# A change to a kernel

A Trainium2 kernel in raw Bass. Each change is traced through the code before it is run; then its result is given, and at the end why.

## The inputs

From the reference program:

~~~python
kernel_name = 'mk_cond_resid_d4_seqx_r4_27de65'
~~~

The reference program's inputs, by name, type and shape:

~~~text
x: float32 [8, 256, 1024]
condB_codebook: float32 [8]
itok_B_0_7: int32 [8]
itok_B_0_23: int32 [8]
itok_B_0_15: int32 [8]
L0_cond_weight: float32 [1024, 1024]
L0_cond_scale_log: float32 [1024, 8, 1]
L0_cond_lora_A: float32 [64, 1024]
L0_cond_lora_B: float32 [1024, 64]
L1_cond_W: float32 [1024, 1024]
L1_cond_Wr: float32 [8, 1024]
L1_cond_A: float32 [8, 16, 1024]
L1_cond_B: float32 [8, 1024, 16]
L2_cond_W: float32 [1024, 1024]
L2_cond_b: float32 [1024]
L2_cond_lora_As: float32 [32, 1024, 16]
L2_cond_lora_Bs: float32 [32, 16, 1024]
L3_cond_weight: float32 [16, 1024, 1024]
~~~

## The kernel

This version passes the check below.

~~~python
from contextlib import ExitStack
import concourse.bass as bass
from concourse import mybir
F32 = mybir.dt.float32
F32R = mybir.dt.float32r
I32 = mybir.dt.int32
ALU = mybir.AluOpType
ACT = mybir.ActivationFunctionType
AX_X = mybir.AxisListType.X
P = 128
D = 1024
KT = D // P
NB = 8
TB = 256
TG = 512
G = NB * TB // TG
NE = 8
R1 = 16
ER = NE * R1
R0 = 64
R2 = 16
NL = 8
U0 = D
UE = U0 + NB * R2
A0 = UE + R2
UO = A0 + ER + NE
EW = UO + R2
TW = ER + NE + R2
S1W = (UE - 0) // 3
S2W = 436
assert 3 * S1W == UE and 3 * S2W >= UO and 3 * S2W <= EW and S1W + P <= 512
RAW = 4
TILES = [("bcat", 0)]
for _k in range(KT):
    TILES += [("w2", _k), ("w1", _k)]
TILES += [("as", 0), ("a", 0)]
TILES += [("w1", KT + _k) for _k in range(2 * KT)]
LEVELS = NL - 1
BEATS = KT * LEVELS
def phase1_plan():
    plan, beat = [], 0
    def beats(n):
        nonlocal beat
        out = [("beat", b) for b in range(beat, min(beat + n, BEATS + LEVELS))]
        beat += len(out)
        return out
    for n, (kind, t) in enumerate(TILES):
        if kind == "w1" and t % KT == 1 and t > KT:
            plan += [("evac", t // KT - 1)]
        plan += [("split", n)]
        if kind == "w1":
            plan += beats(1 if t < KT else 2)
    plan += beats(4) + [("evac", 2)]
    plan += beats(BEATS + LEVELS)
    return plan + [("evac", q) for q in (3, 4, 5)]
def chunk(q):
    return (0, q * S1W, S1W) if q < 3 else (1, (q - 3) * S2W, S2W)
def build(nc, x, cb, lang, id2, id3, w0, scale_log, lora_a, lora_bt, w1, wrt, at, bcat,
          w2t, b, las, lbs, w3t, y):
    plan = phase1_plan()
    with ExitStack() as ctx:
        def sb(name, shape, dt):
            return ctx.enter_context(nc.sbuf_tensor(name, shape, dt))
        def sem(name):
            return ctx.enter_context(nc.semaphore(name))
        e_hi = sb("e_hi", [P, KT, EW], F32R)
        e_lo = sb("e_lo", [P, KT, EW], F32R)
        with ExitStack() as early:
            w0_n = early.enter_context(nc.sbuf_tensor("w0_n", [P, KT, D], F32))
            w0_delta = early.enter_context(nc.sbuf_tensor("w0_delta", [P, KT, D], F32))
        w0_hi = sb("w0_hi", [P, KT, D], F32R)
        w0_lo = sb("w0_lo", [P, KT, D], F32R)
        ring_hi = sb("ring_hi", [P, 4, 512], F32R)
        ring_lo = sb("ring_lo", [P, 4, 512], F32R)
        raw = sb("raw", [P, RAW, D], F32)
        xraw = sb("xraw", [P, 2, D], F32)
        tmp = sb("tmp", [P, 6, 512], F32)
        bc_hi = sb("bc_hi", [P, D], F32R)
        bc_lo = sb("bc_lo", [P, D], F32R)
        br_hi = sb("br_hi", [P, UE], F32R)
        br_lo = sb("br_lo", [P, UE], F32R)
        br_now_hi = sb("br_now_hi", [P, 2, R2], F32R)
        br_now_lo = sb("br_now_lo", [P, 2, R2], F32R)
        h2_k = sb("h2_k", [96, TG], F32R)
        h2_tok = sb("h2_tok", [P, 4, 2 * R2], F32)
        g_tok = sb("g_tok", [P, 4, ER], F32)
        ident = sb("ident", [P, P], F32)
        wr_raw = sb("wr_raw", [P, KT, NE], F32)
        bias_col = sb("bias_col", [P, KT], F32)
        scl = sb("scl", [P, KT, NE], F32)
        rscl = sb("rscl", [P, KT, NE], F32)
        cbt = sb("cbt", [P, 6, NL], F32)
        cbs = sb("cbs", [P, 4], F32)
        thr = sb("thr", [P, NL], F32)
        dif = sb("dif", [P, NL], F32)
        iota_i = sb("iota_i", [P, NE], I32)
        iota_f = sb("iota_f", [P, NE], F32)
        lang_i = sb("lang_i", [P, NB], I32)
        lang_f = sb("lang_f", [P, NB], F32)
        lbias = sb("lbias", [P, NB, NE], F32)
        ids_sb = sb("ids_sb", [1, 2, NB], I32)
        lg = sb("lg", [P, 4, NE], F32)
        mx = sb("mx", [P, 4, 4], F32)
        gw = sb("gw", [P, 6, 4], F32)
        oh = sb("oh", [P, 3, 4, NE], F32)
        ps = ctx.enter_context(nc.psum_tensor("ps", [P, 8, 512], F32))
        x_hi = w0_hi[:, 0:4, :].rearrange("p a (c t) -> p (a c) t", t=TG)
        x_lo = w0_lo[:, 0:4, :].rearrange("p a (c t) -> p (a c) t", t=TG)
        x3_hi = w0_hi[:, 4:8, :].rearrange("p a (c t) -> p (a c) t", t=TG)
        x3_lo = w0_lo[:, 4:8, :].rearrange("p a (c t) -> p (a c) t", t=TG)
        gt_hi, gt_lo = bc_hi[:, 0:TG], bc_lo[:, 0:TG]
        bs_half = [bc_hi[0:96, TG:D], bc_lo[0:96, TG:D]]
        bs_raw = tmp[0:96, 4:6, :].rearrange("p a c -> p (a c)")
        acc = [tmp[:, 0:2, :], xraw[:, 0, :].rearrange("p (h c) -> p h c", h=2)]
        lvl = [tmp[:, 2:4, :], xraw[:, 1, :].rearrange("p (h c) -> p h c", h=2)]
        s_small = sem("s_small")
        s_ids = sem("s_ids")
        s_lora = sem("s_lora")
        lora_hi = sem("lora_hi")
        lora_lo = sem("lora_lo")
        s_w0t = [sem(f"s_w0_{t}") for t in range(KT)]
        s_raw = [sem(f"s_raw{i}") for i in range(RAW)]
        diag_done = sem("diag_done")
        hi_done = sem("hi_done")
        lo_done = sem("lo_done")
        lo_pool = sem("lo_pool")
        delta_mm = sem("delta_mm")
        delta_out = sem("delta_out")
        w1_used = sem("w1_used")
        bank_done = sem("bank_done")
        ev_hi = sem("ev_hi")
        ev_lo = sem("ev_lo")
        n_done = sem("n_done")
        q_acc = sem("q_acc")
        q_add = sem("q_add")
        q_ste = sem("q_ste")
        q_scaled = sem("q_scaled")
        q_diag = sem("q_diag")
        q_hi = sem("q_hi")
        q_lo = sem("q_lo")
        s_exp = sem("s_exp")
        s_set = sem("s_set")
        s_ident = sem("s_ident")
        s_iota = sem("s_iota")
        s_zero = sem("s_zero")
        s_x = [sem(f"s_x{i}") for i in range(2)]
        s_w3 = [sem(f"s_w3_{i}") for i in range(RAW)]
        s_bs = sem("s_bs")
        x_hi_done = sem("x_hi_done")
        x_lo_done = sem("x_lo_done")
        x_used = sem("x_used")
        w3_diag = sem("w3_diag")
        w3_hi = sem("w3_hi")
        w3_lo = sem("w3_lo")
        ring_free = sem("ring_free")
        now_ready = sem("now_ready")
        bs_hi1 = sem("bs_hi1")
        bs_done = sem("bs_done")
        t_done = sem("t_done")
        gate = sem("gate")
        e_exp = sem("e_exp")
        g_done = sem("g_done")
        gt_mm = sem("gt_mm")
        gt_hi_done = sem("gt_hi_done")
        gt_done = sem("gt_done")
        h2_mm = sem("h2_mm")
        h2_tok_done = sem("h2_tok_done")
        h2t_mm = sem("h2t_mm")
        h2_hi_done = sem("h2_hi_done")
        h2_done = sem("h2_done")
        x3_mm = sem("x3_mm")
        x3_hi_done = sem("x3_hi_done")
        x3_done = sem("x3_done")
        y_mm = sem("y_mm")
        y_free = sem("y_free")
        y_out = [sem(f"y_out{i}") for i in range(4)]
        block = ctx.enter_context(nc.Block())
        def raw_use(n):
            return n % RAW, 16 * (n // RAW + 1)
        as_n = TILES.index(("as", 0))
        def as_extra(n):
            return 16 * (NB - 1) if n >= as_n and n % RAW == as_n % RAW else 0
        def hi_count(n):
            return n + 1 + (n > TILES.index(("a", 0)))
        def diag_count(n):
            return sum(TILES[i][0] in ("w1", "w2") for i in range(n + 1))
        def by_pool(n):
            return TILES[n][0] == "w1" and TILES[n][1] >= KT
        def lo_of(n):
            return (lo_pool if by_pool(n) else lo_done), sum(by_pool(i) == by_pool(n) for i in range(n + 1))
        stack_b, stack_a, stack_al = br_hi[:, 0:D], br_lo[:, 0:D], e_lo[:, KT - 1, 0:D]
        SET_RSCL, SET_END = 1, 23
        Y_BANKS = [[3, 4, 5, 6], [0, 2, 1, 7]]
        X_CREDIT, W3_CREDIT, BS_CREDIT, Y_CREDIT = 2, 2 * RAW, 2, 16
        GATE_STEPS, GATE_DV = 21, 14
        @block.sync
        def _(sp):
            sp.dma_start(ids_sb[0:1, 0, :], id2.rearrange("(o n) -> o n", o=1)).then_inc(s_ids, 16)
            sp.dma_start(ids_sb[0:1, 1, :], id3.rearrange("(o n) -> o n", o=1)).then_inc(s_ids, 16)
            def small(dst, src):
                sp.dma_start(dst, src).then_inc(s_small, 16)
            def load_raw(n):
                kind, t = TILES[n]
                slot, _ = raw_use(n)
                if n >= RAW:
                    sp.wait_ge(*lo_of(n - RAW))
                k = t % KT
                if kind == "as":
                    for i in range(NB):
                        a = sp.value_load(ids_sb[0:1, 0, i:i + 1], min_val=0, max_val=las.shape[0] - 1)
                        sp.dma_start(raw[:, slot, i * P:(i + 1) * P],
                                     las[bass.ds(a, 1)].rearrange("a p c -> p (a c)")).then_inc(s_raw[slot], 16)
                else:
                    src = {"bcat": bcat, "a": at}.get(kind)
                    if src is None:
                        src = (w1 if kind == "w1" else w2t)[k * P:(k + 1) * P, :]
                    sp.dma_start(raw[:, slot, :], src).then_inc(s_raw[slot], 16)
            def load_w0(t):
                sp.dma_start(w0_n[:, t, :], w0[t * P:(t + 1) * P, :]).then_inc(s_w0t[t], 16)
            for half in (slice(0, R0), slice(R0, P)):
                sp.dma_start(xraw[half, 0, :], lora_bt).then_inc(s_lora, 16)
                sp.dma_start(xraw[half, 1, :], lora_a).then_inc(s_lora, 16)
            for n in range(RAW):
                load_raw(n)
            small(scl[:, :, :], scale_log)
            small(cbt[:, 0, :], cb.rearrange("(o n) -> o n", o=1).to_broadcast([P, NL]))
            small(lang_i[:, :], lang.rearrange("(o n) -> o n", o=1).to_broadcast([P, NB]))
            small(wr_raw[:, :, :], wrt)
            small(bias_col[:, :], b)
            load_w0(0)
            sp.wait_ge(s_ids, 32)
            w0_at = 1
            for n in range(RAW, len(TILES)):
                load_raw(n)
                if TILES[n][0] == "w1" and TILES[n][1] % 2 == 0 and w0_at < KT:
                    load_w0(w0_at)
                    w0_at += 1
            def load_x(g, i):
                sp.wait_ge(x_lo_done, 4 * g + i + 1)
                sp.dma_start(xraw[:, i % 2, :], x[bass.ds(g, 1), :, i * D:(i + 1) * D]
                             .rearrange("g p c -> p (g c)")).then_inc(s_x[i % 2], 16)
            def load_w3(g, j, k):
                slot = k % RAW
                a = sp.value_load(ids_sb[0:1, 1, bass.ds(2 * g + j, 1)], min_val=0,
                                  max_val=w3t.shape[0] - 1)
                sp.wait_ge(w3_lo, 2 * (16 * g + 8 * j + k + 1))
                sp.dma_start(raw[:, slot, :], w3t[bass.ds(a, 1), k * P:(k + 1) * P, :]
                             .rearrange("a p c -> p (a c)")).then_inc(s_w3[slot], 16)
            def load_bs(g):
                for j in range(2):
                    a = sp.value_load(ids_sb[0:1, 0, bass.ds(2 * g + j, 1)], min_val=0,
                                      max_val=lbs.shape[0] - 1)
                    sp.wait_ge(bs_done, 2 * (g + 1))
                    for c in range(3):
                        sp.dma_start(bs_raw[32 * c + R2 * j:32 * c + R2 * (j + 1), :],
                                     lbs[bass.ds(a, 1)].rearrange("a r c -> (a r) c")).then_inc(s_bs, 16)
            def group(g, last):
                load_bs(g)
                for k in range(KT):
                    load_w3(g, 0, k)
                if not last:
                    for i in range(4):
                        load_x(g + 1, i)
                for k in range(KT):
                    load_w3(g, 1, k)
            for i in range(4):
                load_x(0, i)
            with sp.Fori(0, G - 1) as g:
                group(g, False)
            group(G - 1, True)
        @block.gpsimd
        def _(pool):
            pool.memset(ident[:, :], 0.0).then_inc(s_ident, 1)
            pool.iota(iota_i[:, :], pattern=[[1, NE]], base=0, channel_multiplier=0).then_inc(s_iota, 1)
            pool.wait_ge(s_ident, 1)
            pool.affine_select(out=ident[:, :], in_=ident[:, :], compare_op=ALU.not_equal, fill=1.0, base=0,
                               pattern=[[-1, P]], channel_multiplier=1).then_inc(s_ident, 1)
            pool.memset(e_hi[:, :, UE:A0].bitcast(F32), 0.0).then_inc(s_zero, 1)
            pool.memset(e_lo[:, :, UE:A0].bitcast(F32), 0.0).then_inc(s_zero, 1)
            pool.memset(e_hi[:, :, UO:EW].bitcast(F32), 0.0).then_inc(s_zero, 1)
            pool.memset(e_lo[:, :, UO:EW].bitcast(F32), 0.0).then_inc(s_zero, 1)
            pool.memset(h2_tok[:, :, :], 0.0).then_inc(s_zero, 1)
            pool.wait_ge(s_ident, 2)
            def add_identity(n):
                kind, t = TILES[n]
                slot, landed = raw_use(n)
                d = raw[:, slot, (t % KT) * P:(t % KT + 1) * P]
                pool.wait_ge(s_raw[slot], landed + as_extra(n))
                pool.tensor_tensor(d, d, ident[:, :], ALU.add).then_inc(diag_done, 1)
            def split_lo(n):
                t = TILES[n][1]
                sl = slice(2 * (t % 2), 2 * (t % 2) + 2)
                pool.wait_ge(hi_done, hi_count(n))
                pool.tensor_tensor(ring_lo[:, sl, :], raw[:, n % RAW, :].rearrange("p (h c) -> p h c", h=2),
                                   ring_hi[:, sl, :].bitcast(F32), ALU.subtract).then_inc(lo_pool, 1)
            def make_n(j):
                if j == 0:
                    pool.wait_ge(s_set, SET_RSCL)
                pool.wait_ge(s_w0t[j], 16)
                pool.wait_ge(delta_out, 2 * (j + 1))
                pool.tensor_tensor(w0_n[:, j, :], w0_n[:, j, :], w0_delta[:, j, :], ALU.add).then_inc(n_done, 1)
                pool.wait_ge(n_done, 2 * j + 1)
                v = w0_n[:, j, :].rearrange("p (g c) -> p g c", g=NE)
                pool.tensor_tensor(v, v, rscl[:, j, :].unsqueeze(2).to_broadcast([P, NE, P]),
                                   ALU.mult).then_inc(n_done, 1)
            def ste(j):
                for h in range(2):
                    a, nn = lvl[j % 2][:, h, :], w0_n[:, j, h * 512:(h + 1) * 512]
                    pool.wait_ge(q_add, 14 * j + 12 + h + 1)
                    pool.tensor_tensor(a, a, nn, ALU.subtract).then_inc(q_ste, 1)
                    pool.wait_ge(q_ste, 4 * j + 2 * h + 1)
                    pool.tensor_tensor(a, a, nn, ALU.add).then_inc(q_ste, 1)
            def w0_identity(j):
                h, c = j * P // 512, j * P % 512
                d = acc[j % 2][:, h, c:c + P]
                pool.wait_ge(q_scaled, 2 * (j + 1))
                pool.tensor_tensor(d, d, ident[:, :], ALU.add).then_inc(q_diag, 1)
            make_n(0)
            for kind, n in plan:
                if kind == "split" and TILES[n][0] in ("w1", "w2"):
                    add_identity(n)
                    if by_pool(n):
                        split_lo(n)
                if kind == "beat":
                    j, level = divmod(n, LEVELS)
                    if level == 0 and j > 0:
                        ste(j - 1)
                    if level == 1 and j + 1 < KT:
                        make_n(j + 1)
                    if level == 2 and j > 0:
                        w0_identity(j - 1)
            def now(g):
                pool.wait_ge(h2_mm, g)
                for j, at_col in ((0, UE), (1, UO)):
                    cols = bass.ds(U0 + R2 * j + 2 * R2 * g, R2)
                    pool.tensor_copy(e_hi[:, :, at_col:at_col + R2], e_hi[:, :, cols]).then_inc(now_ready, 1)
                    pool.tensor_copy(e_lo[:, :, at_col:at_col + R2], e_lo[:, :, cols]).then_inc(now_ready, 1)
                    pool.tensor_copy(br_now_hi[:, j, :], br_hi[:, cols]).then_inc(now_ready, 1)
                    pool.tensor_copy(br_now_lo[:, j, :], br_lo[:, cols]).then_inc(now_ready, 1)
            def w3_identity(g, j, k):
                slot = k % RAW
                d = raw[:, slot, k * P:(k + 1) * P]
                pool.wait_ge(s_w3[slot], 16 * (4 * g + 2 * j + k // RAW + 1))
                pool.tensor_tensor(d, d, ident[:, :], ALU.add).then_inc(w3_diag, 1)
            def group(g, last):
                for j in range(2):
                    for k in range(KT):
                        w3_identity(g, j, k)
                        if j == 0 and k == 5 and not last:
                            now(g + 1)
            pool.wait_ge(ev_lo, 6 * KT)
            now(0)
            with pool.Fori(0, G - 1) as g:
                group(g, False)
            group(G - 1, True)
        @block.scalar
        def _(act):
            act.wait_ge(s_lora, 64)
            act.activation(stack_b, xraw[:, 0, :], ACT.Copy).then_inc(lora_hi, 1)
            act.activation(stack_a, xraw[:, 1, :], ACT.Copy).then_inc(lora_hi, 1)
            act.wait_ge(s_small, 16 * 5)
            act.activation(scl[:, :, :], scl[:, :, :], ACT.Exp).then_inc(s_exp, 1)
            for i in range(2 * KT):
                j, h = divmod(i, 2)
                act.wait_ge(delta_mm, i + 1)
                act.activation(w0_delta[:, j, h * 512:(h + 1) * 512], ps[:, i % 8, :], ACT.Copy,
                               scale=0.5).then_inc(delta_out, 1)
            def split_hi(n):
                kind, t = TILES[n]
                slot, landed = raw_use(n)
                src = raw[:, slot, :]
                act.wait_ge(s_raw[slot], landed + as_extra(n))
                if kind in ("w1", "w2"):
                    act.wait_ge(diag_done, diag_count(n))
                if kind == "w1":
                    if t >= 2:
                        q_old, k_old = divmod(t - 2, KT)
                        if k_old == KT - 1:
                            act.wait_ge(bank_done, KT * (q_old + 1))
                        else:
                            act.wait_ge(w1_used, (KT - 1) * q_old + k_old + 1)
                    dst = ring_hi[:, 2 * (t % 2):2 * (t % 2) + 2, :]
                    src = src.rearrange("p (h c) -> p h c", h=2)
                elif kind == "w2":
                    dst = e_hi[:, t, 0:D]
                elif kind == "bcat":
                    dst = bc_hi[:, :]
                elif kind == "as":
                    dst = e_hi[:, :, U0:UE].rearrange("p k (b r) -> p k b r", b=NB)
                    src = src.rearrange("p (b k r) -> p k b r", b=NB, k=KT)
                elif kind == "a":
                    dst = e_hi[:, :, A0:A0 + ER]
                    src = src.rearrange("p (k c) -> p k c", k=KT)
                act.activation(dst, src, ACT.Copy).then_inc(hi_done, 1)
                if kind == "a":
                    act.activation(e_hi[:, :, A0 + ER:UO], wr_raw[:, :, :], ACT.Copy).then_inc(hi_done, 1)
            def beat(b):
                j, level = divmod(b, LEVELS)
                if j < KT:
                    for h in range(2):
                        if level > 0:
                            act.wait_ge(q_acc, 14 * j + 2 * (level - 1) + h + 1)
                            act.activation(lvl[j % 2][:, h, :], acc[j % 2][:, h, :], ACT.Identity,
                                           bias=dif[:, LEVELS - 1 - level:LEVELS - level]).then_inc(q_add, 1)
                if level == 0 and j > 0:
                    for h in range(2):
                        act.wait_ge(q_acc, 14 * (j - 1) + 2 * (LEVELS - 1) + h + 1)
                        act.activation(lvl[(j - 1) % 2][:, h, :], acc[(j - 1) % 2][:, h, :], ACT.Identity,
                                       bias=cbt[:, 1, 0:1]).then_inc(q_add, 1)
                if level == 4 and j > 0:
                    act.wait_ge(q_diag, j)
                    act.activation(w0_hi[:, j - 1, :].rearrange("p (h c) -> p h c", h=2),
                                   acc[(j - 1) % 2][:, :, :], ACT.Copy).then_inc(q_hi, 1)
            def evac(q):
                step, c0, w = chunk(q)
                for m in range(KT):
                    act.wait_ge(bank_done, KT * q + m + 1)
                    ins = act.activation(e_hi[:, m, c0:c0 + w], ps[:, m, 0:w], ACT.Copy)
                    if step == 0 and m < 3:
                        ins.then_inc(ev_hi, 1)
                        ins = act.activation(br_hi[:, c0 + m * P:c0 + (m + 1) * P], ps[:, m, w:w + P], ACT.Copy)
                    ins.then_inc(ev_hi, 1)
            act.wait_ge(s_set, SET_END)
            for kind, n in plan:
                if kind == "split":
                    split_hi(n)
                elif kind == "beat":
                    beat(n)
                else:
                    evac(n)
            def split_x(g, i):
                act.wait_ge(s_x[i % 2], 16 * (2 * g + i // 2 + 1))
                act.activation(x_hi[:, 2 * i:2 * i + 2, :], xraw[:, i % 2, :].rearrange("p (c t) -> p c t", c=2),
                               ACT.Copy).then_inc(x_hi_done, 1)
            def split_w3(g, j, k):
                act.wait_ge(w3_diag, 16 * g + 8 * j + k + 1)
                for h in range(2):
                    old = 2 * k + h - 4
                    done = (2 * KT - 2) * (2 * g + j)
                    if old >= 0:
                        act.wait_ge(ring_free, done + (2 * KT - 2) + old + 1)
                    elif old < -2:
                        act.wait_ge(ring_free, done + (2 * KT - 2) + old + 3)
                    else:
                        act.wait_ge(y_mm, 4 * (2 * g + j) + 2 * (old + 3))
                    act.activation(ring_hi[:, (2 * k + h) % 4, :], raw[:, k % RAW, h * 512:(h + 1) * 512],
                                   ACT.Copy).then_inc(w3_hi, 1)
            def y_evac(g, j):
                for i in range(4):
                    n = 8 * g + 4 * j + i
                    h, t = divmod(i, 2)
                    act.wait_ge(y_mm, 4 + n + 1)
                    act.wait_ge(y_out[i], Y_CREDIT + 16 * (2 * g + j))
                    act.activation(tmp[:, i, :], ps[:, Y_BANKS[j][2 * t + h], :], ACT.Copy).then_inc(y_free, 1)
                    act.wait_ge(y_free, KT + n + 1)
                    act.dma_start(y[bass.ds(4 * g + 2 * j + t, 1), :, h * 512:(h + 1) * 512]
                                  .rearrange("t p c -> p (t c)"), tmp[:, i, :]).then_inc(y_out[i], 16)
            def group(g, last):
                split_w3(g, 0, 0)
                split_w3(g, 0, 1)
                act.wait_ge(gate, GATE_STEPS * g + GATE_DV)
                act.activation(gw[:, 1, :], gw[:, 0, :], ACT.Exp).then_inc(e_exp, 1)
                act.wait_ge(s_bs, 96 * (g + 1))
                act.wait_ge(t_done, g + 1)
                for h in range(2):
                    act.activation(bs_half[h], bs_raw[:, h * 512:(h + 1) * 512], ACT.Copy).then_inc(bs_hi1, 1)
                act.wait_ge(gt_mm, g + 1)
                act.activation(gt_hi, ps[:, 7, :], ACT.Copy).then_inc(gt_hi_done, 1)
                act.wait_ge(h2_mm, g + 1)
                for j in range(2):
                    src = ps[:, 5 + j, 0:2 * TW].rearrange("p (t c) -> p t c", t=2)
                    src = src[:, :, 0:R2] if j == 0 else src[:, :, TW - R2:TW]
                    act.activation(h2_tok[:, 2 * j:2 * j + 2, R2 * j:R2 * (j + 1)], src, ACT.Copy,
                                   scale=2.0).then_inc(h2_tok_done, 1)
                act.wait_ge(h2t_mm, g + 1)
                act.activation(h2_k[0:32, :], ps[0:32, 7, :], ACT.Copy).then_inc(h2_hi_done, 1)
                act.activation(h2_k[32:64, :], ps[0:32, 7, :], ACT.Copy).then_inc(h2_hi_done, 1)
                for m in range(KT):
                    act.wait_ge(x3_mm, KT * g + m + 1)
                    act.activation(x3_hi[:, m, :], ps[:, m % 5, :], ACT.Identity,
                                   bias=bias_col[:, m:m + 1]).then_inc(x3_hi_done, 1)
                for k in range(2, KT):
                    split_w3(g, 0, k)
                    if k >= 4 and not last:
                        if k == 4:
                            act.wait_ge(x_used, g + 1)
                        split_x(g + 1, k - 4)
                split_w3(g, 1, 0)
                split_w3(g, 1, 1)
                y_evac(g, 0)
                for k in range(2, KT):
                    split_w3(g, 1, k)
                y_evac(g, 1)
            act.sem_inc(y_free, KT)
            for i in range(4):
                act.sem_inc(y_out[i], Y_CREDIT)
            for i in range(4):
                split_x(0, i)
            with act.Fori(0, G - 1) as g:
                group(g, False)
            group(G - 1, True)
            for i in range(4):
                act.wait_ge(y_out[i], Y_CREDIT + 16 * 2 * G)
        @block.vector
        def _(dve):
            steps = [0]
            def link(ins):
                steps[0] += 1
                ins.then_inc(s_set, 1)
                dve.wait_ge(s_set, steps[0])
            def minus(out, whole, hi):
                return dve.tensor_tensor(out, whole, hi.bitcast(F32), ALU.subtract)
            dve.memset(stack_al[R0:P, :].bitcast(F32), 0.0).then_inc(lora_lo, 1)
            dve.wait_ge(lora_hi, 1)
            minus(stack_b[R0:P, :], xraw[R0:P, 0, :], stack_b[R0:P, :]).then_inc(lora_lo, 1)
            dve.wait_ge(lora_hi, 2)
            minus(stack_al[0:R0, :], xraw[0:R0, 1, :], stack_a[0:R0, :]).then_inc(lora_lo, 1)
            dve.wait_ge(s_exp, 1)
            link(dve.reciprocal(rscl[:, :, :], scl[:, :, :]))
            raw_cb, cbn, neg, t = cbt[:, 0, :], cbt[:, 1, :], cbt[:, 2, :], cbt[:, 3, 0:LEVELS]
            link(dve.tensor_scalar(neg, raw_cb, -1.0, None, ALU.mult))
            link(dve.tensor_tensor(neg, neg, raw_cb, ALU.max))
            link(dve.tensor_reduce(cbs[:, 0:1], neg, AX_X, ALU.max))
            link(dve.tensor_scalar(cbs[:, 1:2], cbs[:, 0:1], 1e-8, None, ALU.max))
            link(dve.reciprocal(cbs[:, 2:3], cbs[:, 1:2]))
            link(dve.tensor_scalar(cbn, raw_cb, cbs[:, 2:3], None, ALU.mult))
            link(dve.tensor_tensor(t, cbn[:, 0:LEVELS], cbn[:, 1:NL], ALU.add))
            link(dve.tensor_scalar(t, t, 0.5, None, ALU.mult))
            def s(i):
                return thr[:, i:i + 1]
            def tt(i):
                return cbt[:, 3, i:i + 1]
            link(dve.tensor_copy(s(3), tt(3)))
            link(dve.tensor_tensor(s(1), tt(1), s(3), ALU.min))
            link(dve.tensor_tensor(s(5), tt(5), s(3), ALU.max))
            link(dve.tensor_tensor(s(0), tt(0), s(1), ALU.min))
            link(dve.tensor_tensor(s(6), tt(6), s(5), ALU.max))
            link(dve.tensor_tensor(s(2), tt(2), s(3), ALU.min))
            link(dve.tensor_tensor(s(2), s(2), s(1), ALU.max))
            link(dve.tensor_tensor(s(4), tt(4), s(3), ALU.max))
            link(dve.tensor_tensor(s(4), s(4), s(5), ALU.min))
            link(dve.tensor_tensor(dif[:, 0:LEVELS], cbn[:, 1:NL], cbn[:, 0:LEVELS], ALU.subtract))
            dve.wait_ge(s_iota, 1)
            link(dve.tensor_copy(iota_f[:, :], iota_i[:, :]))
            link(dve.tensor_copy(lang_f[:, :], lang_i[:, :]))
            link(dve.tensor_tensor(lbias[:, :, :], iota_f[:, :].unsqueeze(1).to_broadcast([P, NB, NE]),
                                   lang_f[:, :].unsqueeze(2).to_broadcast([P, NB, NE]), ALU.is_equal))
            link(dve.tensor_scalar(lbias[:, :, :], lbias[:, :, :], 5.0, None, ALU.mult))
            assert steps[0] == SET_END, steps[0]
            def split_lo(n):
                kind, t = TILES[n]
                slot, _ = raw_use(n)
                src = raw[:, slot, :]
                dve.wait_ge(hi_done, hi_count(n))
                if kind == "w1":
                    a, b_ = ring_lo, ring_hi
                    sl = slice(2 * (t % 2), 2 * (t % 2) + 2)
                    ins = minus(a[:, sl, :], src.rearrange("p (h c) -> p h c", h=2), b_[:, sl, :])
                elif kind == "w2":
                    if t == KT - 1:
                        dve.wait_ge(delta_mm, 2 * KT)
                    ins = minus(e_lo[:, t, 0:D], src, e_hi[:, t, 0:D])
                elif kind == "bcat":
                    ins = minus(bc_lo[:, :], src, bc_hi[:, :])
                elif kind == "as":
                    ins = minus(e_lo[:, :, U0:UE].rearrange("p k (b r) -> p k b r", b=NB),
                                src.rearrange("p (b k r) -> p k b r", b=NB, k=KT),
                                e_hi[:, :, U0:UE].rearrange("p k (b r) -> p k b r", b=NB))
                elif kind == "a":
                    ins = minus(e_lo[:, :, A0:A0 + ER], src.rearrange("p (k c) -> p k c", k=KT),
                                e_hi[:, :, A0:A0 + ER])
                ins.then_inc(lo_done, 1)
                if kind == "a":
                    dve.wait_ge(hi_done, hi_count(n) + 1)
                    minus(e_lo[:, :, A0 + ER:UO], wr_raw[:, :, :], e_hi[:, :, A0 + ER:UO]).then_inc(s_zero, 1)
            def beat(b):
                j, level = divmod(b, LEVELS)
                if j < KT:
                    for h in range(2):
                        nn = w0_n[:, j, h * 512:(h + 1) * 512]
                        a, l = acc[j % 2][:, h, :], lvl[j % 2][:, h, :]
                        k = LEVELS - 1 - level
                        if level == 0:
                            dve.wait_ge(n_done, 2 * (j + 1))
                            if j >= 2:
                                dve.wait_ge(q_lo, j - 1)
                            ins = dve.tensor_scalar(a, nn, s(k), dif[:, k:k + 1], ALU.is_gt, ALU.mult)
                        else:
                            dve.wait_ge(q_add, 14 * j + 2 * (level - 1) + h + 1)
                            ins = dve.scalar_tensor_tensor(out=a, in0=nn, scalar=s(k), in1=l,
                                                           op0=ALU.is_gt, op1=ALU.mult)
                        ins.then_inc(q_acc, 1)
                if level == 1 and j > 0:
                    p = j - 1
                    for h in range(2):
                        dve.wait_ge(q_ste, 4 * p + 2 * (h + 1))
                        for c in range(4):
                            cols = slice(c * P, (c + 1) * P)
                            ins = dve.scalar_tensor_tensor(
                                out=acc[p % 2][:, h, cols], in0=lvl[p % 2][:, h, cols],
                                scalar=scl[:, p, 4 * h + c:4 * h + c + 1],
                                in1=w0_delta[:, p, h * 512 + c * P:h * 512 + (c + 1) * P],
                                op0=ALU.mult, op1=ALU.add)
                        ins.then_inc(q_scaled, 1)
                if level == 5 and j > 0:
                    p = j - 1
                    dve.wait_ge(q_hi, j)
                    v = w0_hi[:, p, :].rearrange("p (h c) -> p h c", h=2)
                    minus(w0_lo[:, p, :].rearrange("p (h c) -> p h c", h=2), acc[p % 2][:, :, :],
                          v).then_inc(q_lo, 1)
            def evac(q):
                step, c0, w = chunk(q)
                for m in range(KT):
                    extra = 3 if step else min(m, 3)
                    base = (KT + 3) * min(q, 3) + KT * max(q - 3, 0)
                    brs = step == 0 and m < 3
                    dve.wait_ge(ev_hi, base + m + 1 + (min(m, 3) if step == 0 else 0) + (1 if brs else 0))
                    ins = minus(e_lo[:, m, c0:c0 + w], ps[:, m, 0:w], e_hi[:, m, c0:c0 + w])
                    if brs:
                        cols = slice(c0 + m * P, c0 + (m + 1) * P)
                        ins = minus(br_lo[:, cols], ps[:, m, w:w + P], br_hi[:, cols])
                    ins.then_inc(ev_lo, 1)
            for kind, n in plan:
                if kind == "split" and not by_pool(n):
                    split_lo(n)
                elif kind == "beat":
                    beat(n)
                elif kind == "evac":
                    evac(n)
                    if n == 2:
                        dve.wait_ge(*lo_of(len(TILES) - 1))
                        dve.sem_inc(w3_lo, W3_CREDIT)
            dve.wait_ge(q_lo, KT)
            dve.wait_ge(ev_lo, 6 * KT)
            dve.sem_inc(x_lo_done, X_CREDIT)
            dve.sem_inc(bs_done, BS_CREDIT)
            def split_x(g, i):
                dve.wait_ge(x_hi_done, 4 * g + i + 1)
                minus(x_lo[:, 2 * i:2 * i + 2, :], xraw[:, i % 2, :].rearrange("p (c t) -> p c t", c=2),
                      x_hi[:, 2 * i:2 * i + 2, :]).then_inc(x_lo_done, 1)
            def split_w3(g, j, k):
                for h in range(2):
                    n = 32 * g + 16 * j + 2 * k + h
                    dve.wait_ge(w3_hi, n + 1)
                    s4 = (2 * k + h) % 4
                    minus(ring_lo[:, s4, :], raw[:, k % RAW, h * 512:(h + 1) * 512],
                          ring_hi[:, s4, :]).then_inc(w3_lo, 1)
            def gating(g):
                n = [0]
                def step(ins):
                    n[0] += 1
                    ins.then_inc(gate, 1)
                    dve.wait_ge(gate, GATE_STEPS * g + n[0])
                def tile(j, c0, c1):
                    return ps[:, 5 + j, 0:2 * TW].rearrange("p (t c) -> p t c", t=2)[:, :, c0:c1]
                h0 = [R2, 0]
                dve.wait_ge(t_done, g + 1)
                for j in range(2):
                    bias = lbias[:, bass.ds(2 * g + j, 1), :].to_broadcast([P, 2, NE])
                    step(dve.tensor_tensor(lg[:, 2 * j:2 * j + 2, :], tile(j, h0[j] + ER, h0[j] + ER + NE),
                                           bias, ALU.add))
                io = iota_f[:, :].unsqueeze(1).to_broadcast([P, 4, NE])
                for i in range(2):
                    if i == 1:
                        step(dve.scalar_tensor_tensor(out=lg[:, :, :], in0=oh[:, 0, :, :], scalar=-3.0e38,
                                                      in1=lg[:, :, :], op0=ALU.mult, op1=ALU.add))
                    step(dve.tensor_reduce(mx[:, i, :], lg[:, :, :], AX_X, ALU.max))
                    step(dve.tensor_tensor(oh[:, 2, :, :], lg[:, :, :],
                                           mx[:, i, :].unsqueeze(2).to_broadcast([P, 4, NE]), ALU.is_equal))
                    step(dve.scalar_tensor_tensor(out=oh[:, 2, :, :], in0=oh[:, 2, :, :], scalar=-float(NE),
                                                  in1=io, op0=ALU.mult, op1=ALU.add))
                    step(dve.tensor_reduce(mx[:, 2 + i, :], oh[:, 2, :, :], AX_X, ALU.min))
                    step(dve.tensor_tensor(oh[:, i, :, :], oh[:, 2, :, :],
                                           mx[:, 2 + i, :].unsqueeze(2).to_broadcast([P, 4, NE]), ALU.is_equal))
                step(dve.tensor_tensor(gw[:, 0, :], mx[:, 1, :], mx[:, 0, :], ALU.subtract))
                assert n[0] == GATE_DV
                dve.wait_ge(e_exp, g + 1)
                step(dve.tensor_scalar(gw[:, 2, :], gw[:, 1, :], 1.0, None, ALU.add))
                step(dve.reciprocal(gw[:, 3, :], gw[:, 2, :]))
                step(dve.tensor_scalar(gw[:, 4, :], gw[:, 3, :], 2.0, None, ALU.mult))
                step(dve.tensor_tensor(gw[:, 5, :], gw[:, 4, :], gw[:, 1, :], ALU.mult))
                for i in range(2):
                    step(dve.tensor_tensor(oh[:, i, :, :], oh[:, i, :, :],
                                           gw[:, 4 + i, :].unsqueeze(2).to_broadcast([P, 4, NE]), ALU.mult))
                step(dve.tensor_tensor(oh[:, 2, :, :], oh[:, 0, :, :], oh[:, 1, :, :], ALU.add))
                for j in range(2):
                    for t in range(2):
                        step_ins = dve.tensor_tensor(
                            g_tok[:, 2 * j + t, :].rearrange("p (e r) -> p e r", e=NE),
                            ps[:, 5 + j, t * TW + h0[j]:t * TW + h0[j] + ER].rearrange("p (e r) -> p e r", e=NE),
                            oh[:, 2, 2 * j + t, :].unsqueeze(2).to_broadcast([P, NE, R1]), ALU.mult)
                        step_ins.then_inc(g_done, 1)
                assert n[0] == GATE_STEPS, n[0]
            def group(g, last):
                split_w3(g, 0, 0)
                split_w3(g, 0, 1)
                gating(g)
                for h in range(2):
                    dve.wait_ge(bs_hi1, 2 * g + h + 1)
                    v = bs_half[h][32:64, :]
                    minus(v, bs_raw[32:64, h * 512:(h + 1) * 512], v).then_inc(bs_done, 1)
                dve.wait_ge(gt_hi_done, g + 1)
                minus(gt_lo, ps[:, 7, :], gt_hi).then_inc(gt_done, 1)
                dve.wait_ge(h2_hi_done, 2 * (g + 1))
                minus(h2_k[64:96, :], ps[0:32, 7, :], h2_k[0:32, :]).then_inc(h2_done, 1)
                for m in range(KT):
                    dve.wait_ge(x3_hi_done, KT * g + m + 1)
                    dve.scalar_tensor_tensor(out=x3_lo[:, m, :], in0=ps[:, m % 5, :], scalar=bias_col[:, m:m + 1],
                                             in1=x3_hi[:, m, :].bitcast(F32), op0=ALU.add,
                                             op1=ALU.subtract).then_inc(x3_done, 1)
                for k in range(2, KT):
                    split_w3(g, 0, k)
                    if k >= 4 and not last:
                        split_x(g + 1, k - 4)
                for k in range(KT):
                    split_w3(g, 1, k)
            for i in range(4):
                split_x(0, i)
            with dve.Fori(0, G - 1) as g:
                group(g, False)
            group(G - 1, True)
        @block.tensor
        def _(pe):
            def product(out, a, b_, start, stop, **kw):
                pe.matmul(out, a[0], b_[0], start=start, stop=False, **kw)
                pe.matmul(out, a[0], b_[1], start=False, stop=False, **kw)
                return pe.matmul(out, a[1], b_[0], start=False, stop=stop, **kw)
            pe.wait_ge(lora_lo, 3)
            for i in range(2 * KT):
                j, h = divmod(i, 2)
                if i >= 8:
                    pe.wait_ge(delta_out, i - 7)
                b_cols, a_cols = slice(j * P, (j + 1) * P), slice(h * 512, (h + 1) * 512)
                pe.matmul(ps[:, i % 8, :], stack_b[:, b_cols], stack_a[:, a_cols], start=True, stop=False)
                pe.matmul(ps[:, i % 8, :], stack_b[:, b_cols], stack_al[:, a_cols], start=False,
                          stop=True).then_inc(delta_mm, 1)
            def run_chunk(q):
                step, c0, w = chunk(q)
                for k in range(KT):
                    rhs = (e_hi[:, k, c0:c0 + w], e_lo[:, k, c0:c0 + w])
                    if step == 0:
                        t = KT * q + k
                        pe.wait_ge(*lo_of(TILES.index(("w1", t))))
                        lhs = (ring_hi, ring_lo)
                    else:
                        pe.wait_ge(q_lo, k + 1)
                        if q == 5 and k == 0:
                            pe.wait_ge(s_zero, 6)
                    for m in range(KT):
                        if k == 0:
                            if q > 0:
                                pe.wait_ge(ev_lo, KT * (q - 1) + m + 1)
                            else:
                                pe.wait_ge(delta_out, KT + m + 1)
                        if step == 0:
                            a = tuple(r[:, 2 * (t % 2) + m // 4, (m % 4) * P:(m % 4 + 1) * P] for r in lhs)
                        else:
                            a = (w0_hi[:, k, m * P:(m + 1) * P], w0_lo[:, k, m * P:(m + 1) * P])
                        ins = product(ps[:, m, 0:w], a, rhs, k == 0, k == KT - 1, skip_group_check=True)
                        if step == 0 and m < 3:
                            cols = slice(c0 + m * P, c0 + (m + 1) * P)
                            ins = product(ps[:, m, w:w + P],
                                          (bc_hi[:, k * P:(k + 1) * P], bc_lo[:, k * P:(k + 1) * P]),
                                          (e_hi[:, k, cols], e_lo[:, k, cols]), False, k == KT - 1,
                                          skip_group_check=True)
                        if k == KT - 1:
                            ins.then_inc(bank_done, 1)
                        elif step == 0 and m == KT - 1:
                            ins.then_inc(w1_used, 1)
                        elif q == 3 and k == 0 and m < 2:
                            ins.then_inc((ring_free, y_mm)[m], (2 * KT - 2, 4)[m])
            for q in range(6):
                run_chunk(q)
            def low_rank(g):
                pe.wait_ge(now_ready, 8 * (g + 1))
                pe.wait_ge(y_free, KT * g + 4)
                for k in range(KT):
                    if k % 2 == 0:
                        pe.wait_ge(x_lo_done, X_CREDIT + 4 * g + k // 2 + 1)
                    for t in range(4):
                        j = t // 2
                        c0 = (UE, A0)[j]
                        rhs = (e_hi[:, k, c0:c0 + TW], e_lo[:, k, c0:c0 + TW])
                        cols = slice(t * P, (t + 1) * P)
                        ins = product(ps[:, 5 + j, (t % 2) * TW:(t % 2 + 1) * TW],
                                      (x_hi[:, k, cols], x_lo[:, k, cols]), rhs,
                                      k == 0 and t % 2 == 0, k == KT - 1, skip_group_check=True)
                ins.then_inc(t_done, 1)
            def x3_main(g, m):
                if m < 3:
                    pe.wait_ge(y_free, KT * g + 5 + m)
                if m >= 5:
                    pe.wait_ge(x3_done, KT * g + m - 4)
                for k in range(KT):
                    cols = slice(m * P, (m + 1) * P)
                    ins = product(ps[:, m % 5, :], (e_hi[:, k, cols], e_lo[:, k, cols]),
                                  (x_hi[:, k, :], x_lo[:, k, :]), k == 0, False, skip_group_check=True)
                if m == KT - 1:
                    ins.then_inc(x_used, 1)
            def x3_close(g, m):
                cols = slice(m * P, (m + 1) * P)
                product(ps[:, m % 5, :], (br_hi[:, cols], br_lo[:, cols]), (gt_hi, gt_lo), False, False,
                        skip_group_check=True)
                ins = pe.matmul(ps[:, m % 5, :], bs_half[m // 4][:, (m % 4) * P:(m % 4 + 1) * P], h2_k[:, :],
                                start=False, stop=True, skip_group_check=True)
                ins.then_inc(x3_mm, 1)
            def turn_g(g):
                pe.wait_ge(g_done, 4 * (g + 1))
                pe.wait_ge(y_free, KT * g + 8)
                for t in range(4):
                    ins = pe.transpose(ps[:, 7, t * P:(t + 1) * P], g_tok[:, t, :], ident[:, :])
                ins.then_inc(gt_mm, 1)
            def h2_add(g):
                pe.wait_ge(gt_done, g + 1)
                for t in range(4):
                    j = t // 2
                    c0 = (t % 2) * TW + (0, TW - R2)[j]
                    cols = slice(t * P, (t + 1) * P)
                    ins = product(ps[:, 5 + j, c0:c0 + R2], (gt_hi[:, cols], gt_lo[:, cols]),
                                  (br_now_hi[:, j, :], br_now_lo[:, j, :]), False, True, skip_group_check=True)
                ins.then_inc(h2_mm, 1)
            def turn_h2(g):
                pe.wait_ge(h2_tok_done, 2 * (g + 1))
                for t in range(4):
                    ins = pe.matmul(ps[0:32, 7, t * P:(t + 1) * P], h2_tok[:, t, :], ident[:, :],
                                    start=True, stop=True)
                ins.then_inc(h2t_mm, 1)
            def y_product(g, j):
                banks = Y_BANKS[j]
                for k in range(KT):
                    if j == 0:
                        pe.wait_ge(x3_done, KT * g + max(k + 1, 5))
                    for h in range(2):
                        pe.wait_ge(w3_lo, W3_CREDIT + 32 * g + 16 * j + 2 * k + h + 1)
                        s4 = (2 * k + h) % 4
                        for t in range(2):
                            cols = slice((2 * j + t) * P, (2 * j + t + 1) * P)
                            ins = product(ps[:, banks[2 * t + h], :], (x3_hi[:, k, cols], x3_lo[:, k, cols]),
                                          (ring_hi[:, s4, :], ring_lo[:, s4, :]), k == 0, k == KT - 1,
                                          skip_group_check=True)
                            if k == KT - 1:
                                ins.then_inc(y_mm, 1)
                        if k < KT - 1:
                            ins.then_inc(ring_free, 1)
            def group(g):
                low_rank(g)
                x3_main(g, 0)
                x3_main(g, 1)
                turn_g(g)
                x3_main(g, 2)
                h2_add(g)
                x3_main(g, 3)
                turn_h2(g)
                x3_main(g, 4)
                pe.wait_ge(h2_done, g + 1)
                pe.wait_ge(bs_done, BS_CREDIT + 2 * (g + 1))
                for m in range(5):
                    x3_close(g, m)
                for m in range(5, KT):
                    x3_main(g, m)
                    x3_close(g, m)
                y_product(g, 0)
                y_product(g, 1)
            pe.wait_ge(s_ident, 2)
            pe.wait_ge(ev_lo, 6 * KT)
            with pe.Fori(0, G - 1) as g:
                group(g)
            group(G - 1)
def kernel(**inputs):
    import numpy as np
    import concourse.bacc as bacc
    from concourse import mybir as mb
    from concourse.bass_utils import run_bass_kernel_spmd
    a = {k: np.asarray(v) for k, v in inputs.items()}
    arrays = {
        "x_t": a["x"].reshape(G, TG, KT, P).transpose(0, 3, 2, 1).reshape(G, P, KT * TG),
        "codebook": a["condB_codebook"],
        "language": a["itok_B_0_7"],
        "adapter2": a["itok_B_0_23"],
        "adapter3": a["itok_B_0_15"],
        "w0": a["L0_cond_weight"],
        "scale_log": a["L0_cond_scale_log"].reshape(KT, P, NE).transpose(1, 0, 2),
        "lora_a": a["L0_cond_lora_A"],
        "lora_b_t": a["L0_cond_lora_B"].T,
        "w1": a["L1_cond_W"],
        "wr_t": a["L1_cond_Wr"].T.reshape(KT, P, NE).transpose(1, 0, 2),
        "a_t": a["L1_cond_A"].reshape(ER, KT, P).transpose(2, 1, 0).reshape(P, KT * ER),
        "b_cat": a["L1_cond_B"].transpose(1, 0, 2).reshape(KT, P, ER).transpose(1, 0, 2).reshape(P, KT * ER),
        "w2_t": a["L2_cond_W"].T,
        "bias2": a["L2_cond_b"].reshape(KT, P).T,
        "as2": a["L2_cond_lora_As"].reshape(-1, KT, P, R2).transpose(0, 2, 1, 3).reshape(-1, P, KT * R2),
        "bs2": a["L2_cond_lora_Bs"],
        "w3_t": a["L3_cond_weight"].transpose(0, 2, 1),
    }
    arrays = {k: np.ascontiguousarray(v) for k, v in arrays.items()}
    nc = bacc.Bacc("TRN2", target_bir_lowering=False, num_devices=1, dynamic_dma_scratch_size=512)
    aps = [nc.dram_tensor(k, v.shape, mb.dt.from_np(v.dtype), kind="ExternalInput").ap()
           for k, v in arrays.items()]
    y = nc.dram_tensor("y", (NB * TB // P, P, D), mb.dt.float32, kind="ExternalOutput").ap()
    build(nc, *aps, y)
    r = run_bass_kernel_spmd(nc, [arrays], core_ids=[0])
    return r.results[0]["y"].reshape(NB, TB, D)
~~~

## The check

Each version is built for the chip and then run in the instruction-level simulator with its race detector on. The run must end, and the outputs must be finite and agree with the reference within bounds. A version can fail by a data race, a semaphore race, a deadlock, NaN or inf, wrong values, a read of memory that it has not written, or a refusal by the build. The simulator fills memory that was never written with NaN and refuses most reads of bytes that still belong to an earlier tile.

## Change 1, to the kernel above

~~~diff
--- before.py
+++ after.py
@@ -41,7 +41,7 @@
     plan, beat = [], 0
     def beats(n):
         nonlocal beat
-        out = [("beat", b) for b in range(beat, min(beat + n, BEATS + LEVELS))]
+        out = [("beat", b) for b in range(beat, min(beat + n, BEATS + LEVELS + 1))]
         beat += len(out)
         return out
     for n, (kind, t) in enumerate(TILES):
@@ -51,7 +51,7 @@
         if kind == "w1":
             plan += beats(1 if t < KT else 2)
     plan += beats(4) + [("evac", 2)]
-    plan += beats(BEATS + LEVELS)
+    plan += beats(BEATS + LEVELS + 1)
     return plan + [("evac", q) for q in (3, 4, 5)]
 def chunk(q):
     return (0, q * S1W, S1W) if q < 3 else (1, (q - 3) * S2W, S2W)
@@ -185,7 +185,7 @@
         def diag_count(n):
             return sum(TILES[i][0] in ("w1", "w2") for i in range(n + 1))
         def by_pool(n):
-            return TILES[n][0] == "w1" and TILES[n][1] >= KT
+            return TILES[n][0] == "w1" and TILES[n][1] % 2 == 1
         def lo_of(n):
             return (lo_pool if by_pool(n) else lo_done), sum(by_pool(i) == by_pool(n) for i in range(n + 1))
         stack_b, stack_a, stack_al = br_hi[:, 0:D], br_lo[:, 0:D], e_lo[:, KT - 1, 0:D]
@@ -323,11 +323,11 @@
                         split_lo(n)
                 if kind == "beat":
                     j, level = divmod(n, LEVELS)
-                    if level == 0 and j > 0:
+                    if level == 0 and 0 < j <= KT:
                         ste(j - 1)
                     if level == 1 and j + 1 < KT:
                         make_n(j + 1)
-                    if level == 2 and j > 0:
+                    if level == 5 and j > 0:
                         w0_identity(j - 1)
             def now(g):
                 pool.wait_ge(h2_mm, g)
@@ -402,12 +402,12 @@
                             act.wait_ge(q_acc, 14 * j + 2 * (level - 1) + h + 1)
                             act.activation(lvl[j % 2][:, h, :], acc[j % 2][:, h, :], ACT.Identity,
                                            bias=dif[:, LEVELS - 1 - level:LEVELS - level]).then_inc(q_add, 1)
-                if level == 0 and j > 0:
+                if level == 0 and 0 < j <= KT:
                     for h in range(2):
                         act.wait_ge(q_acc, 14 * (j - 1) + 2 * (LEVELS - 1) + h + 1)
                         act.activation(lvl[(j - 1) % 2][:, h, :], acc[(j - 1) % 2][:, h, :], ACT.Identity,
                                        bias=cbt[:, 1, 0:1]).then_inc(q_add, 1)
-                if level == 4 and j > 0:
+                if level == 6 and j > 0:
                     act.wait_ge(q_diag, j)
                     act.activation(w0_hi[:, j - 1, :].rearrange("p (h c) -> p h c", h=2),
                                    acc[(j - 1) % 2][:, :, :], ACT.Copy).then_inc(q_hi, 1)
@@ -575,6 +575,12 @@
                     minus(e_lo[:, :, A0 + ER:UO], wr_raw[:, :, :], e_hi[:, :, A0 + ER:UO]).then_inc(s_zero, 1)
             def beat(b):
                 j, level = divmod(b, LEVELS)
+                if level == 0 and j > 1:
+                    p = j - 2
+                    dve.wait_ge(q_hi, p + 1)
+                    v = w0_hi[:, p, :].rearrange("p (h c) -> p h c", h=2)
+                    minus(w0_lo[:, p, :].rearrange("p (h c) -> p h c", h=2), acc[p % 2][:, :, :],
+                          v).then_inc(q_lo, 1)
                 if j < KT:
                     for h in range(2):
                         nn = w0_n[:, j, h * 512:(h + 1) * 512]
@@ -590,7 +596,7 @@
                             ins = dve.scalar_tensor_tensor(out=a, in0=nn, scalar=s(k), in1=l,
                                                            op0=ALU.is_gt, op1=ALU.mult)
                         ins.then_inc(q_acc, 1)
-                if level == 1 and j > 0:
+                if level == 4 and 0 < j <= KT:
                     p = j - 1
                     for h in range(2):
                         dve.wait_ge(q_ste, 4 * p + 2 * (h + 1))
@@ -602,12 +608,6 @@
                                 in1=w0_delta[:, p, h * 512 + c * P:h * 512 + (c + 1) * P],
                                 op0=ALU.mult, op1=ALU.add)
                         ins.then_inc(q_scaled, 1)
-                if level == 5 and j > 0:
-                    p = j - 1
-                    dve.wait_ge(q_hi, j)
-                    v = w0_hi[:, p, :].rearrange("p (h c) -> p h c", h=2)
-                    minus(w0_lo[:, p, :].rearrange("p (h c) -> p h c", h=2), acc[p % 2][:, :, :],
-                          v).then_inc(q_lo, 1)
             def evac(q):
                 step, c0, w = chunk(q)
                 for m in range(KT):
~~~

### Trace

1. The hunks in order.
- `beats` and the final `beats(...)`: the cap rises from 63 to 64 beats, adding beat 63 (j=9, level 0).
- `by_pool`: the owner of the lo split (`ring_lo`, `lo_pool`, `lo_done`) moves from "w1, t >= 8" to "w1, t odd".
- Pool beat: `ste` is limited to j <= KT, and `w0_identity` moves from level 2 to 5 (`q_ste`, `q_diag`, `acc`).
- Scalar beat: the final level is limited to j <= KT, and the `w0_hi` copy moves from level 4 to 6 (`q_add`, `q_hi`).
- Vector beat: the `w0_lo` subtract moves from level 5 of block j to level 0 of block j+1 (`q_lo`), and the scale step moves from level 1 to 4 (`q_scaled`).

2. Plan length. BEATS = 56 and LEVELS = 7, so beats are 0..63. Before `("evac", 2)` come 8 + 32 + 4 = 44 beats, and 44..63 follow it. Beat 63 gives j=9, level 0. Vector runs the subtract for p=7, while Pool and Scalar skip it by `0 < j <= KT`. `w0_lo[:, 7]` is therefore produced and `q_lo` reaches 8. This closes.

3. Does the moved chain of waits cycle?
- Block j=1: Scalar level 0 waits `q_acc` 13 and 14, from Vector beat 6. Pool `ste(0)` waits `q_add` 13 and 14.
- Vector level 4 waits `q_ste` 2 and 4 and raises `q_scaled` to 2. Pool level 5 waits `q_scaled` 2 and raises `q_diag` to 1. Scalar level 6 waits `q_diag` 1 and raises `q_hi` to 1.
- Vector block 2 level 0 waits `q_hi` 1, raises `q_lo` to 1, then waits `q_lo` j-1 = 1.
- Last block j=8: level 4 gives `q_scaled` 16, level 5 gives `q_diag` 8, level 6 gives `q_hi` 8, and beat 63 gives `q_lo` 8. Each producer sits at an earlier beat than its consumer, so no cycle is found.

4. Buffers of that chain. `acc[0]` is rewritten at block 2 level 0, after `q_lo` 1. That increment follows Scalar's read (`q_hi` 1) and Vector's own read. `lvl[0]` is rewritten by Scalar at block 2 level 1, after `q_acc` 29, whose Vector instruction stands behind `q_hi` 1, hence behind `q_scaled` 2. `w0_hi[:, p]` reuses the bytes of `w0_n[:, p]`, last read by `ste(p)`, and `q_ste` leads to `q_scaled`, `q_diag` and the copy. `w0_lo[:, p]` reuses `w0_delta[:, p]`, last read by the scale step before `q_hi`. All are ordered.

5. Tile numbers for the new `by_pool`. n=0 bcat, n=1 w2_0, n=2 w1_0, n=3 w2_1, n=4 w1_1, n=5 w2_2, n=6 w1_2, n=7 w2_3, n=8 w1_3, up to n=16 w1_7, n=17 as, n=18 a, n=19..34 w1_8..w1_23. Tile n=4 now yields `lo_of(4)` = (`lo_pool`, 1). Tile n=3 is still Vector's, with `lo_of(3)` = (`lo_done`, 4) for tiles 0, 1, 2, 3.

6. Ring reuse. `ring_lo` slots 2:4 are now always Pool's and slots 0:2 always Vector's. The hi split of t=3 waits `w1_used` 2, raised after the PE reads for t=1, and Pool's subtract waits `hi_done` for t=3. PE reads of the older `ring_lo` are thus covered. `load_raw(8)` waits `lo_of(4)` = `lo_pool` 1, which covers slot 0. These close.

7. The credit on `w3_lo`. `dve.wait_ge(*lo_of(len(TILES) - 1))` is now `lo_pool` 12, naming only t odd. Do the even tiles t=20, 22 have their raw reads finished when SP reuses `raw`? `evac(2)` waits `ev_hi`, which follows `bank_done` for q=2, and PE raised that after waiting on `lo_of` for every w1 tile through t=23. Vector therefore reaches `sem_inc(w3_lo, ...)` with those completions behind it. This closes.

8. What else did the PE wait for w1 tiles guard? In `run_chunk(0)`, `rhs = (e_hi[:, k, c0:c0 + w], e_lo[:, k, c0:c0 + w])`, and the only wait at k is `pe.wait_ge(*lo_of(TILES.index(("w1", t))))`, apart from the `delta_out` waits at k=0. `e_lo[:, k, 0:D]` is written by Vector's split of w2_k, which increments `lo_done`.
- k=0: the wait is `lo_done` 3, covering bcat, w2_0 and w1_0. Ordered.
- k=1: the wait was `lo_done` 5, which included w2_1. It is now `lo_pool` 1. PE then reads `e_lo[:, 1, 0:384]` in the second matmul of `product`, and in the bcat product for m < 3.

9. Does another path order Vector's write of `e_lo[:, 1, 0:D]` (n=3) before that read? `lo_pool` 1 is raised by Pool after `hi_done` 5. Scalar raises `hi_done` 5 after `s_raw[0]` 32 and `diag_done` 4. The `s_raw[0]` load of n=4 waits `lo_done` 1, bcat alone. `diag_done` comes from Pool's additions, which wait only on raw loads. Before split n=4, Scalar and Pool pass beat 0 and `make_n(0)`, neither of which waits on Vector's n=3. SP's loads up to n=4 also do not wait on it. PE's previous wait was `lo_done` 3. No edge is found from n=3's completion to PE at k=1.

10. The same at a middle trip. k=3: PE waits `lo_pool` 2, from n=8. Scalar's split of n=8 follows beat 2, which waits `q_acc` 3 and 4 from Vector beat 1, standing before Vector's n=7. `load_raw(8)` waits `lo_pool` 1. Nothing waits `lo_done` for w2_3. The last trip k=7 reads `e_lo[:, 7]`, whose Vector split n=15 waits `delta_mm` 16, while PE waits only `lo_pool` 4 from n=16. It is open likewise.

11. Can it occur in time? Vector's n=3 and Pool's n=4 each wait on Scalar, one hi split apart. Vector also has beat 0 in front of n=3, and splits 1 and 2. The engines run unsynchronised except through semaphores, so an unordered write and read remain even where Vector happens to be early. Were it late, PE's read would be one of memory not yet written, or of old `stack_al` data at k=7.

12. Deadlock of the early Pool splits. Pool reaches n=4 after `make_n(0)`, which needs `delta_out` 2 and `s_w0t[0]`, neither depending on `lo_pool`. `make_n(1)` at beat 1 needs `load_w0(1)`, issued after raw n=6, which waits `lo_of(2)`. No cycle appears.

13. Weighing. The beat rescheduling holds. The ownership change removes the `lo_done` edge that protected `e_lo[:, k]` for odd k in chunk 0, on every schedule, first at k=1. The forecast is a data race between Vector's w2_1 lo split and PE's matmul. Wrong values are possible only as a consequence of a late write.

Verdict before the run: it fails with a data race (chance of passing: 4 in 100).

### Result

The version failed with a data race.

~~~text
RaceCondition: Single-core race (core 0)
READ(e_lo) without proper synchronization with prior op WRITE(e_lo) which is DVE instruction #32, but this READ is only synchronized with DVE instructions through #29.
Prior Instruction I-2474 : DVE TensorTensor wait:S[hi_done]>=4 out=[dt.float32r@e_lo_set+1320:[[10560, 128], [1, 1024]]] in=[dt.float32@raw_set+3072:[[4096, 128], [1, 1024]], dt.float32@e_hi_set+1320:[[10560, 128], [1, 1024]]] op=AluOpType.subtract  update:S[lo_done]++1
Current Instruction I-3497 :  PE Matmult out=[dt.float32@ps_set:[[4096, 128], [1, 384]]] in=[dt.float32r@e_lo_set+1320:[[10560, 128], [1, 384]], dt.float32r@ring_hi_set+1024:[[2048, 128], [1, 128]]] start_tensor_calc=False stop_tensor_calc=False tile_size=(128, 128) tile_position=(0, 0) 
~~~

## Trying a fix

Steps 8 and 9 found this. DVE #32 is the w2_1 low split (`hi_done` 4, `e_lo` offset 1320, so k=1); #29 is w1_0's, PE's last `lo_done` 3. The matmul's `ring_hi` offset 1024 is t=1. PE needs the w2_k `lo_done` count throughout chunk 0.

~~~diff
--- before.py
+++ after.py
@@ -742,4 +742,6 @@
                         t = KT * q + k
                         pe.wait_ge(*lo_of(TILES.index(("w1", t))))
+                        if q == 0:
+                            pe.wait_ge(*lo_of(TILES.index(("w2", k))))
                         lhs = (ring_hi, ring_lo)
                     else:
~~~

At odd k, PE now waits `lo_done` 4, 7, 10 and 13, the counts of w2_1, w2_3, w2_5 and w2_7; even k is already covered. Chunks 1 and 2 inherit the order, and the `as` columns stand behind `evac`. These splits precede w1_k in the plan and need no later PE result, so no cycle appears. The remaining risk is a hidden fault in the moved beats or the raw slots, whose counts recount correctly. Chance of passing: 91 in 100.

The patched version passed the check.

The pass confirms that the added `lo_done` wait orders the `e_lo` write before the PE read, in the simulator; the patched version was not run on a chip. It cures the fault and keeps the whole change. At even k the wait repeats what w1_k's `lo_done` wait already gives. At odd k it gives up only a start before the w2_k split is done. The beat moves were never run apart from it.

## Why change 1 failed

The rule that decides the case comes from the message: a read of bytes that another engine wrote needs a wait, direct or through other engines, that covers the write. In the kernel before the change, w1_1 (n=4) was split by Vector too, so `lo_of(4)` meant `lo_done` 5 and covered n=3. After it, `lo_of(4)` is `lo_pool` 1, which Pool raises with no wait on Vector's n=3.

A chip is exposed too: the Trainium skill's overview says engines synchronize only through semaphores and unsynced access is a real hazard. Whether the read comes early there is not run.

The trace in hindsight. The forecast was right. Steps 8 and 9 decided it, with the exact pair of the message.

Step 9 is loose: "PE's previous wait was `lo_done` 3" is false, since `delta_out` waits up to 16 follow it at k=0. Scalar raises them with no wait on Vector's w2_1 split, so the finding stands.

Step 10 says "Nothing waits `lo_done` for w2_3". False: `load_raw(11)` waits `lo_of(7)`, `lo_done` 7, and PE at k=4 waits a later count. Neither orders the split before the k=3 read.

Step 3 ends with "Each producer sits at an earlier beat than its consumer". That is false for `q_add`: Scalar raises it in the same beat in which Pool's `ste` and Vector's level steps wait for it. Scalar's own waits there are on Vector's earlier beats, so no cycle follows. Step 6's "always" holds only for phase 1, since Vector's `split_w3` later writes all four `ring_lo` slots.

The failing run settles k=1 alone. The open reads at k=3, 5 and 7 are argued from the code, and the patched version's wait covers them. Its pass supports steps 2 to 4 on the moved beats in the simulator.

To carry over. When a tile's split moves to another engine and semaphore, list every other write that the old cumulative count covered, here `e_lo` of w2_k under w1_k's `lo_done` wait, and for each write that the waiting engine still relies on, find a wait that orders it, direct or through another engine.
